# A change to a kernel

A Trainium2 kernel in raw Bass. Each change is traced through the code before it is run; then its result is given, and at the end why.

## The inputs

From the reference program:

~~~python
kernel_name = 'mk_adj_ffn_d1_adj_r2_26b363'
_drawn_inputs = setup_inputs
def setup_inputs(seed: int=0):
    np.random.seed(seed)
    _w = jnp.asarray
    def _rec_inputs():
        import jax
        import jax.numpy as jnp
        _gk = jax.random.key(seed)
        x = -0.0005207 + 1.001 * jax.random.normal(jax.random.fold_in(_gk, 1), (32, 256, 256), jnp.float32)
        _a = jax.random.bernoulli(jax.random.fold_in(_gk, 2), 0.015625, (32, 256, 256))
        adj = _a.astype(jnp.int32)
        return (x, adj)
    x, adj = _rec_inputs()
    def _L0_gnn_setup():
        import jax, jax.numpy as jnp
        import numpy as np
        NEG_INF = -1e+30
        NEG_SLOPE = 0.2
        key = jax.random.key(seed)
        k1, k2, k3, k4, k5 = jax.random.split(key, 5)
        B, N, D, H = (2, 1024, 256, 8)
        k = D // H
        return {'x': jax.random.normal(k1, (B, N, D), dtype=jnp.float32), 'A': jax.random.randint(k2, (B, N, N), 0, 2, dtype=jnp.int32), 'W_proj': jax.random.normal(k3, (D, D), dtype=jnp.float32) * (1.0 / np.sqrt(D)), 'W_att': jax.random.normal(k4, (H, 2 * k), dtype=jnp.float32) * (1.0 / np.sqrt(2 * k)), 'b_att': jax.random.normal(k5, (H,), dtype=jnp.float32) * 0.01}
    _L0_gnn_all = _L0_gnn_setup()
    _L0_gnn_in = {k: v for k, v in _L0_gnn_all.items() if k in ('W_proj', 'W_att', 'b_att')}
    del _L0_gnn_all
    def _L0_ffn_setup():
        import jax, jax.numpy as jnp
        import numpy as np
        B, C, IN_LEN, OUT_LEN, E, TOP_K, N_I = (1, 4096, 256, 256, 8, 2, 16)
        key = jax.random.key(seed)
        ks = jax.random.split(key, 8)
        w = lambda k, shape, sc=0.02: jax.random.normal(k, shape, dtype=jnp.float32) * sc
        return {'x': jax.random.normal(ks[0], (B, C, IN_LEN), dtype=jnp.float32), 'Ins_tk': jax.random.normal(ks[1], (B, N_I, OUT_LEN), dtype=jnp.float32), 'gate_w': w(ks[2], (IN_LEN, E)), 'expert_w': w(ks[3], (E, IN_LEN, OUT_LEN)), 'expert_b': jnp.zeros((E, OUT_LEN), dtype=jnp.float32), 'gamma_w': w(ks[4], (E, OUT_LEN)), 'beta_w': w(ks[5], (E, OUT_LEN, OUT_LEN)), 'rmod_w': w(ks[6], (OUT_LEN, E))}
    _L0_ffn_all = _L0_ffn_setup()
    _L0_ffn_in = {k: v for k, v in _L0_ffn_all.items() if k in ('Ins_tk', 'gate_w', 'expert_w', 'expert_b', 'gamma_w', 'beta_w', 'rmod_w')}
    del _L0_ffn_all
    return {'x': x, 'adj': adj, 'L0_gnn_W_proj': _L0_gnn_in['W_proj'], 'L0_gnn_W_att': _L0_gnn_in['W_att'], 'L0_gnn_b_att': _L0_gnn_in['b_att'], 'L0_ffn_Ins_tk': _L0_ffn_in['Ins_tk'], 'L0_ffn_gate_w': _L0_ffn_in['gate_w'], 'L0_ffn_expert_w': _L0_ffn_in['expert_w'], 'L0_ffn_expert_b': _L0_ffn_in['expert_b'], 'L0_ffn_gamma_w': _L0_ffn_in['gamma_w'], 'L0_ffn_beta_w': _L0_ffn_in['beta_w'], 'L0_ffn_rmod_w': _L0_ffn_in['rmod_w']}
def setup_inputs(seed=0):
    import zlib
    import numpy as np
    out = dict(_drawn_inputs(seed))
    spreads = {'L0_ffn_expert_b': (0.0, 0.8)}
    factors = {'L0_gnn_b_att': 22.269,
     'L0_ffn_Ins_tk': 2.781,
     'L0_ffn_gate_w': 3.451,
     'L0_ffn_expert_w': 8.0,
     'L0_ffn_gamma_w': 8.0,
     'L0_ffn_beta_w': 2.882,
     'L0_ffn_rmod_w': 6.505}
    for name, (base, spread) in spreads.items():
        noise = np.random.default_rng([zlib.crc32(name.encode()), seed]).standard_normal(out[name].shape)
        drawn = base * np.exp(spread * noise) if base else spread * noise
        out[name] = jnp.asarray(drawn.astype(out[name].dtype))
    for name, factor in factors.items():
        out[name] = (out[name] * factor).astype(out[name].dtype)
    return out
~~~

## The kernel

This version passes the check below. Parts that the changes do not touch are left out, as marked.

~~~python
from contextlib import ExitStack
import concourse.bass as bass
from concourse import mybir
F32 = mybir.dt.float32
F32R = mybir.dt.float32r
BF16 = mybir.dt.bfloat16
I32 = mybir.dt.int32
ALU = mybir.AluOpType
ACT = mybir.ActivationFunctionType
AX = mybir.AxisListType
P = 128
EPS = 1e-5
SLOPE = 0.2
MASKED = -1e30
SENTINEL = -3e38
BOUND = 30.0
AR = 2
RING = 8
PARTS = 3
LAG = 5
FILL = 4
def program(nc, x, adj, W_proj, W_att, b_att, ins_tk, gate_w, expert_w, expert_b, gamma_t, beta_w, rmod_w, out):
    G, N, D = x.shape
    H, two_k = W_att.shape
    KH = two_k // 2
    E = gate_w.shape[1]
    NI = ins_tk.shape[1]
    T = N // P
    K = D // P
    HA = 2 * H
    X1 = KH + 1
    assert T == 2 and K == 2 and H * KH == D and D == N and E == 8 and G % 2 == 0
    row_dram = nc.dram_tensor("row_dram", [2, H * N], F32, kind="Internal").ap()
    with ExitStack() as ctx:
        def sb(name, shape, dt=F32):
            return ctx.enter_context(nc.sbuf_tensor(name, shape, dt))
        def bank(name, n=1):
            return ctx.enter_context(nc.psum_tensor(name, [P, 512] if n == 1 else [P, n, 512], F32))
        def sem(name):
            return ctx.enter_context(nc.semaphore(name))
# ... lines 41 to 60 left out
        Q = big[:, :, :, :].rearrange("p k e d -> p (k e d)").bitcast(BF16).rearrange("p (b u h i) -> p b u h i", b=2, u=T, h=H)
# ... lines 62 to 83 left out
        V = Vr[0:E, :]
# ... lines 85 to 89 left out
        xn = sb("xn", [P, T, D])
# ... lines 91 to 107 left out
        arow = sb("arow", [H, N])
# ... lines 109 to 148 left out
        bT, bX, bS = bank("bT"), bank("bX"), bank("bS")
# ... lines 150 to 153 left out
        names = """id_zero id_one eye16 consts w_in att_in small_in exp_in beta_in watt_prod watt_sum wp_hi wp_lo
            insm_mm insm_sb mod_mm mod_sb diag gate_hi gate_lo exp_scaled exp_hi exp_lo bet_mm v_raw v_hi v_lo v_sel v_sb
            wsq_d wsq_mm bnd_max bnd_ok flag_d x_in adj_in"""
        fast_names = """a_stats a_mv a_var a_rstd a_xn a_xT a_hi a_lo a_xp a_ev a_src a_beta a_mb a_mT a_mneg a_rT a_row
            row_out abc_in b_q b_thr b_t b_rho b_xe b_p0 b_r b_p1 b_p2 b_sum b_S b_Sb
            r_mm r_t0 r_n r_e r_ds r_rd r_o r_z r_x1
            c_stats c_mv c_var c_rstd c_xn c_xT c_hi c_lo c_lT c_lTs c_lb c_lg c_m8 c_vals c_lgm c_rep c_sel c_ex c_sum
            c_rec c_es c_cmb c_ch c_cl c_c3 c_cT c_cTs
            d_mm d_dve d_act d_link d_pool f_fin f_out"""
        slow_names = """stats_d mv_d vare_d rstd_d xn_d xT_mm xTh_d xTl_d xp_mm xh_d asrc_d adst_d mask1 mask2
# ... lines 164 to 169 left out
        def held(eng, name, value, const=("id_one", 2)):
            if isinstance(value, int):
                eng.wait_ge(s[name], value)
            else:
                register = eng.to_reg(value)
                eng.wait_ge(s[const[0]], const[1])
                eng.wait_ge(s[name], register)
        def fast_path(eng):
            eng.wait_ge(s["flag_d"], 1)
            return eng.value_load(flag[0:1, 0:1], min_val=0, max_val=1)
        def iterations(eng, body, end=G):
            def graphs(it):
                return [it - i if 0 <= it - i < G else None for i in range(LAG + 1)]
            for it in range(LAG + 1):
                body(it % 2, *graphs(it))
            with eng.Fori(LAG + 1, end, 2) as it:
                body(0, *(it - i for i in range(LAG + 1)))
                body(1, *(it + 1 - i for i in range(LAG + 1)))
            for it in range(end, G + LAG):
                body(it % 2, *graphs(it))
        def following(a):
            return None if a is None or (isinstance(a, int) and a + 1 == G) else a + 1
        block = ctx.enter_context(nc.Block())
        @block.sync
        def _(sp):
            def load_x(g, slot):
                sp.dma_start(x_all[:, slot], x[g].rearrange("(p t) d -> p t d", t=T)).then_inc(s["x_in"], 16)
            def load_adj(g, slot):
                sp.dma_start(adj_ring[:, slot], adj[g].rearrange("(p t) n -> p t n", t=T)).then_inc(s["adj_in"], 16)
            sp.dma_start(Wp[:, :, 0:D], W_proj.rearrange("(k p) o -> p k o", p=P)).then_inc(s["w_in"], 16)
            sp.dma_start(Watt[:, :, :, :].rearrange("p h c k -> p (h c k)"),
                         W_att.rearrange("h k -> (h k)").partition_broadcast(P)).then_inc(s["att_in"], 16)
            sp.dma_start(batt[:, :], b_att.partition_broadcast(P)).then_inc(s["att_in"], 16)
            load_x(0, 0)
            load_adj(0, 0)
            load_x(1, 1)
            sp.dma_start(insr[:, :], ins_tk[0]).then_inc(s["small_in"], 16)
            sp.dma_start(gate[:, :, :], gate_w.rearrange("(k p) e -> p k e", p=P)).then_inc(s["small_in"], 16)
            sp.dma_start(rmod[:, :, :], rmod_w.rearrange("(k p) e -> p k e", p=P)).then_inc(s["small_in"], 16)
            sp.dma_start(gammaT[:, :, :], gamma_t.rearrange("(k p) e -> p k e", p=P)).then_inc(s["small_in"], 16)
            sp.dma_start(expb[:, :], expert_b).then_inc(s["small_in"], 16)
            for k in range(K):
                sp.dma_start(big[:, k], expert_w[:, k * P:(k + 1) * P].rearrange("e p d -> p e d")).then_inc(s["exp_in"], 16)
            for k in range(K):
                sp.dma_start(beta_sb[:, k], beta_w[:, k * P:(k + 1) * P].rearrange("e p d -> p e d")).then_inc(s["beta_in"], 16)
            def body(par, a, b, r, c, d, f):
                if a is not None and not (isinstance(a, int) and a + 2 >= G):
                    sp.wait_ge(s["x_in"], (a + 2) * 16)
                    load_x(a + 2, (a + 2) % RING)
                if a is not None and not (isinstance(a, int) and a + 1 == G):
                    sp.wait_ge(s["adj_in"], (a + 1) * 16)
                    if not isinstance(a, int) or a >= 1:
                        sp.wait_ge(s["a_mb"], a)
                    load_adj(a + 1, 1 - par)
                if a is not None:
                    sp.wait_ge(s["a_row"], a + 1)
                    sp.dma_start(row_dram[par].rearrange("(h i) -> h i", h=H), arow[:, :]).then_inc(s["row_out"], 16)
                    sp.wait_ge(s["row_out"], (a + 1) * 16)
                    sp.dma_start(abc[:, par], row_dram[par].partition_broadcast(P)).then_inc(s["abc_in"], 16)
                if f is not None:
                    sp.wait_ge(s["f_fin"], f + 1)
                    sp.dma_start(out[f].rearrange("(p t) d -> p t d", t=T), acc2[:, 1 - par]).then_inc(s["f_out"], 16)
            with sp.If(fast_path(sp) == 1):
                iterations(sp, body, G - 4)
                sp.wait_ge(s["f_out"], G * 16)
            with sp.Else():
                sp.sem_inc(s["out_d"], 16)
                sp.wait_ge(s["bet_mm"], 1)
                for first, last in ((1, AR), (AR, G)):
                    with sp.Fori(first, last) as g:
                        if first == AR:
                            sp.wait_ge(s["x_in"], g * 16)
                            load_x(g, g)
                        sp.wait_ge(s["w_in"], 16)
                        sp.wait_ge(s["adj_in"], g * 16)
                        if first == AR:
                            sp.wait_ge(s["mask1"], (g - AR + 1) * T)
                        load_adj(g, g % AR)
                with sp.Fori(0, G) as g:
                    sp.wait_ge(s["e_acc"], (g + 1) * T * E)
                    sp.dma_start(out[g].rearrange("(p t) d -> p t d", t=T), acc[:, :, :]).then_inc(s["out_d"], 16)
                sp.wait_ge(s["out_d"], (G + 1) * 16)
        @block.gpsimd
        def _(pool):
# ... lines 254 to 274 left out
            def rsqrt(pre, g, m, v, o):
                held(pool, pre + "_mv", (g + 1) * T)
                pool.tensor_scalar(v[:, :], m[:, :, 1], EPS, 1.0, ALU.add, ALU.mult).then_inc(s[pre + "_var"], 1)
                pool.wait_ge(s[pre + "_var"], g + 1)
                pool.tensor_tensor(o[:, :], v[:, :], mhalf[:, :], ALU.pow).then_inc(s[pre + "_rstd"], 1)
            def expert_scaled():
                pool.wait_ge(s["exp_in"], 16 * K)
                pool.wait_ge(s["mod_sb"], 3)
                for half in range(2):
                    es = slice(half * E // 2, (half + 1) * E // 2)
                    pool.tensor_tensor(big[:, :, es, :], big[:, :, es, :],
                                       gam_all[:, es].unsqueeze(1).unsqueeze(3).broadcast_to([P, K, E // 2, D]), ALU.mult).then_inc(s["exp_scaled"], 1)
            def fold(t, g, q):
                y = ybuf[:, 2 * t:2 * t + 2]
                pool.wait_ge(s["d_act"], g * 4 + 3 + t)
                pool.tensor_tensor(y[:, 0], y[:, 0], y[:, 1], ALU.add).then_inc(s["d_pool"], 1)
                pool.wait_ge(s["d_pool"], g * 4 + 2 * t + 1)
                pool.tensor_tensor(yfold[:, q, t, :], y[:, 0, 0, :], y[:, 0, 1, :], ALU.add).then_inc(s["d_pool"], 1)
            def body(par, a, b, r, c, d, f):
                other = 1 - par
                xe_t = xe[:, :, :, :, :].rearrange("p t h c k -> p t (h c k)")
                def weighed():
                    pool.wait_ge(s["a_ev"], (b + 1) * T)
                    pool.wait_ge(s["a_beta"], b + 1)
                    if not (isinstance(b, int) and b == 0):
                        pool.wait_ge(s["b_p2"], b)
                    pool.tensor_tensor(xe[:, :, :, :, :].rearrange("p t h c k -> p (t h) c k"),
                                       xh1[:, other].rearrange("p t h k -> p (t h) k").unsqueeze(2).broadcast_to([P, T * H, 2, X1]),
                                       beta2[:, :, :, :].rearrange("p t h c -> p (t h) c").unsqueeze(3).broadcast_to([P, T * H, 2, X1]),
                                       ALU.mult).then_inc(s["b_xe"], 1)
                def quotient(t):
                    pool.wait_ge(s["r_rd"], r * T + t + 1)
                    pool.tensor_tensor(oo[:, t, :].rearrange("p (h k) -> p h k", h=H), nn[:, t, :, 0:KH],
                                       rden[:, t, :].unsqueeze(2).broadcast_to([P, H, KH]), ALU.mult).then_inc(s["r_o"], 1)
                if b is not None:
                    weighed()
                if c is not None:
                    rsqrt("c", c, mv2, vare2, rstd2)
                if f is not None:
                    fold(1, f, other)
                if r is not None:
                    quotient(0)
                if b is not None:
                    pool.wait_ge(s["b_p0"], b + 1)
                    pool.tensor_tensor(xe_t, xe_t, xp[:, other, :, 0, :], ALU.subtract).then_inc(s["b_r"], 1)
                    if not (isinstance(b, int) and b == 0):
                        pool.wait_ge(s["b_S"], b)
                    pool.tensor_tensor(xsum[:, :, :], xh1[:, other, 0, :, 0:KH], xh1[:, other, 1, :, 0:KH], ALU.add).then_inc(s["b_sum"], 1)
                if b is not None:
                    pool.wait_ge(s["b_p1"], b + 1)
                    pool.tensor_tensor(xp[:, other, :, 2, :], xe_t, xp[:, other, :, 1, :], ALU.subtract).then_inc(s["b_p2"], 1)
                if r is not None:
                    quotient(1)
                if d is not None:
                    fold(0, d, par)
                if following(a) is not None:
                    if a is not None:
                        pool.wait_ge(s["a_xn"], (a + 1) * T)
                    rsqrt("a", following(a), mv, vare, rstd)
            with pool.If(fast_path(pool) == 1):
# ... lines 335 to 354 left out
        def _(act):
            act.preload_act_table(ACT.Exp)
            def expert_upper():
                for half in range(2):
                    es = slice(half * E // 2, (half + 1) * E // 2)
                    act.wait_ge(s["exp_scaled"], half + 1)
                    for k in range(K):
                        ins = act.activation(Weh[:, k, es, :].rearrange("p e d -> p (e d)"),
                                             big[:, k, es, :].rearrange("p e d -> p (e d)"), ACT.Copy)
                    ins.then_inc(s["exp_hi"], 1)
            def body(par, a, b, r, c, d, f):
                other = 1 - par
                def scaled(k, y):
                    if d is None:
                        return
                    q, t = (k - 1) // T, (k - 1) % T
                    act.wait_ge(s["d_mm"], d * 9 + k + 1)
                    act.wait_ge(s["c_cmb"], d + 1)
                    if not (isinstance(d, int) and d == 0):
                        act.wait_ge(s["d_pool"], (d - 1) * 4 + 2 * (t + 1))
                    for i in range(2):
                        ins = act.activation(ybuf[:, y, i, :], bE[k % 3][:, i * D:(i + 1) * D], ACT.Copy,
                                             scale=cmb2[:, par, t, 2 * q + i:2 * q + i + 1])
                    ins.then_inc(s["d_act"], 1)
                def evacuate(t):
                    act.wait_ge(s["a_xp"], a * T + t + 1)
                    act.activation(xh1[:, par, t, :, 0:KH], bX[:, 0:D].rearrange("p (h k) -> p h k", h=H), ACT.Copy)
                    act.activation(ab[:, par, t, :], bX[:, D:D + HA], ACT.Copy).then_inc(s["a_ev"], 1)
                def part(i, ready):
                    act.wait_ge(s[ready], b + 1)
                    act.activation(xp[:, other, :, i, :], xe[:, :, :, :, :].rearrange("p t h c k -> p t (h c k)"),
                                   ACT.Copy).then_inc(s[f"b_p{i}"], 1)
                def crossings(pair):
                    if b is None:
                        return
                    if pair == 0:
                        act.wait_ge(s["abc_in"], (b + 1) * 16)
                    if not (isinstance(b, int) and b == 0):
                        act.wait_ge(s["b_q"], (b - 1) * 4 + pair + 1)
                    for h in (2 * pair, 2 * pair + 1):
                        for u in range(T):
                            ins = act.activation(tb[:, u, h, :], abc[:, other, h * N:(h + 1) * N], ACT.Identity,
                                                 bias=ab[:, other, u, H + h:H + h + 1])
                    ins.then_inc(s["b_t"], 1)
                if b is not None:
                    if not (isinstance(b, int) and b < 2):
                        act.wait_ge(s["r_t0"], (b - 1) * T)
                    act.wait_ge(s["a_src"], b + 1)
# ... lines 403 to 405 left out
                if a is not None:
                    act.wait_ge(s["a_xT"], a + 1)
                    act.activation(xTh[:, :, :, :].rearrange("p k t n -> p (k t n)"), bT[:, :], ACT.Copy).then_inc(s["a_hi"], 1)
                if b is not None:
                    part(0, "b_xe")
                scaled(1, 0)
                scaled(2, 2)
                if a is not None:
                    evacuate(0)
                if c is not None:
                    act.wait_ge(s["c_xT"], c + 1)
                    act.activation(fTh[:, other].rearrange("p k t n -> p (k t n)"), bT[:, :], ACT.Copy).then_inc(s["c_hi"], 1)
                crossings(1)
                if a is not None:
                    evacuate(1)
                if b is not None:
                    part(1, "b_r")
                if c is not None:
                    act.wait_ge(s["c_lT"], c + 1)
                    act.activation(lgT[:, :], bS[0:E, 0:N], ACT.Copy).then_inc(s["c_lTs"], 1)
                if a is not None:
                    act.wait_ge(s["a_ev"], (a + 1) * T)
                    act.activation(beta2[:, :, :, 0], ab[:, par, :, H:HA], ACT.Exp)
                    act.activation(beta2[:, :, :, 1], ab[:, par, :, H:HA], ACT.Exp, scale=SLOPE).then_inc(s["a_beta"], 1)
                crossings(2)
                if c is not None:
                    act.wait_ge(s["c_lgm"], c + 1)
                    act.activation(ex[:, :, :].rearrange("p t e -> p (t e)"), lgm[:, :, :].rearrange("p t e -> p (t e)"),
                                   ACT.Exp).then_inc(s["c_ex"], 1)
                if a is not None:
                    act.wait_ge(s["a_rT"], a + 1)
                    if not (isinstance(a, int) and a == 0):
                        act.wait_ge(s["row_out"], a * 16)
                    act.activation(arow[:, :], bS[0:H, 0:N], ACT.Copy).then_inc(s["a_row"], 1)
                if b is not None:
                    act.wait_ge(s["b_S"], b + 1)
                    act.activation(sbc[:, other, :], bX[:, 0:D], ACT.Copy).then_inc(s["b_Sb"], 1)
                crossings(3)
                if a is not None:
                    act.wait_ge(s["a_mT"], a + 1)
                    act.activation(mtn[:, par].rearrange("p u i -> p (u i)"), bS[:, 0:N].bitcast(BF16), ACT.Copy,
                                   scale=-1.0).then_inc(s["a_mneg"], 1)
                scaled(5, 1)
                if c is not None:
                    act.wait_ge(s["c_cT"], c + 1)
                    act.activation(cT3[:, other].rearrange("e t n -> e (t n)"), bS[0:3 * E, 0:N], ACT.Copy).then_inc(s["c_cTs"], 1)
                scaled(8, 3)
                if isinstance(a, int) and a == 0:
                    expert_upper()
            with act.If(fast_path(act) == 1):
                iterations(act, body)
            with act.Else():
                expert_upper()
                with act.Fori(0, G) as g:
                    act.wait_ge(s["xT_mm"], g + 1)
                    act.activation(xTh[:, :, :, :].rearrange("p k t n -> p (k t n)"), pT[:, :], ACT.Copy).then_inc(s["xTh_d"], 1)
                    act.wait_ge(s["xp_mm"], (g + 1))
                    for t, bk in enumerate((pA, pB)):
                        act.activation(xh[:, t, :], bk[:, 0:D], ACT.Copy).then_inc(s["xh_d"], 1)
                    for n in range(T * H):
                        act.wait_ge(s["l_d"], g * T * H + n + 1)
                        act.activation(prob[:, :], lsc[:, :], ACT.Exp, bias=rmax[:, 3:4], accum_out=psum_row[:, :]).then_inc(s["prob_d"], 1)
                        act.wait_ge(s["pT_mm"], g * T * H + n + 1)
                        act.activation(probT[:, :, :].rearrange("p t n -> p (t n)"), pT[:, 0:N], ACT.Copy).then_inc(s["pT_d"], 1)
                with act.Fori(0, G) as g:
                    act.wait_ge(s["fxT_mm"], g + 1)
                    act.activation(xTh[:, :, :, :].rearrange("p k t n -> p (k t n)"), pT[:, :], ACT.Copy).then_inc(s["fxTh_d"], 1)
                    for t in range(T):
                        act.wait_ge(s["nmx_d"], g * T + t + 1)
                        act.activation(ex[:, t, :], lg[:, t, 0:E], ACT.Exp, bias=nmx[:, t:t + 1], accum_out=exs[:, t:t + 1]).then_inc(s["ex_d"], 1)
                    act.wait_ge(s["cT_mm"], g + 1)
                    act.activation(cT[:, :, :].rearrange("e t n -> e (t n)"), pB[0:E, 0:N], ACT.Copy).then_inc(s["cT_d"], 1)
        @block.vector
        def _(dve):
# ... lines 480 to 508 left out
            dve.wait_ge(s["insm_mm"], 1)
            dve.tensor_copy(insm[:, :], bS[:, 0:K]).then_inc(s["insm_sb"], 1)
            dve.wait_ge(s["mod_mm"], 1)
            dve.tensor_copy(gam_all[:, :], bS[:, 16:16 + E]).then_inc(s["mod_sb"], 1)
            dve.tensor_copy(rgam[:, :], bS[:, 32:32 + E]).then_inc(s["mod_sb"], 1)
            dve.tensor_copy(gam_col[:, :], bS[0:E, 48:49]).then_inc(s["mod_sb"], 1)
            dve.wait_ge(s["mod_sb"], 3)
            dve.wait_ge(s["id_one"], 4)
# ... lines 517 to 521 left out
            def expert_lower(half):
                es = slice(half * E // 2, (half + 1) * E // 2)
                dve.wait_ge(s["exp_hi"], half + 1)
                dve.tensor_tensor(Wel[:, :, es, :], big[:, :, es, :], Weh[:, :, es, :].bitcast(F32), ALU.subtract).then_inc(s["exp_lo"], 1)
            def v_rows():
                dve.wait_ge(s["bet_mm"], 1)
                dve.tensor_copy(Vr[:, :], bE[0][0:3 * E, 0:D]).then_inc(s["v_raw"], 1)
                dve.wait_ge(s["v_raw"], 1)
                dve.tensor_copy(Vh[:, :], Vr[:, :]).then_inc(s["v_hi"], 1)
                dve.wait_ge(s["v_hi"], 1)
                dve.tensor_tensor(Vl[:, :], Vr[:, :], Vh[:, :].bitcast(F32), ALU.subtract).then_inc(s["v_lo"], 1)
                dve.wait_ge(s["v_lo"], 1)
                dve.tensor_scalar(Vl[:, :], Vl[:, :], rowsel[:, 1:2], None, ALU.mult).then_inc(s["v_sel"], 1)
                dve.wait_ge(s["v_sel"], 1)
                dve.scalar_tensor_tensor(V3[:, :], Vh[:, :].bitcast(F32), rowsel[:, 0:1], Vl[:, :], ALU.mult, ALU.add).then_inc(s["v_sb"], 1)
            def moments(t, g, ready, rows, st, pre):
                held(dve, ready, rows)
                dve.bn_stats(st[:, t, :], x_all[:, g % RING, t, :]).then_inc(s[pre + "_stats"], 1)
            def mean_variance(g, st, m, pre):
                held(dve, pre + "_stats", (g + 1) * T)
                for t in range(T):
                    dve.bn_aggr(m[:, t, :], st[:, t, :]).then_inc(s[pre + "_mv"], 1)
            def body(par, a, b, r, c, d, f):
                other = 1 - par
                def targets(pair):
                    if b is None:
                        return
                    dve.wait_ge(s["b_t"], b * 4 + pair + 1)
                    dve.wait_ge(s["b_thr"], b + 1)
                    dve.tensor_tensor(Q[:, other, :, 2 * pair:2 * pair + 2, :], tb[:, :, 2 * pair:2 * pair + 2, :],
                                      thr[:, :, :].unsqueeze(2).broadcast_to([P, T, 2, N]), ALU.is_le).then_inc(s["b_q"], 1)
                def expert(k, half, number, before):
                    if d is None:
                        return
                    q, t = (k - 1) // T, (k - 1) % T
                    if half == 0:
                        dve.wait_ge(s["d_mm"], d * 9 + k + 1)
                        dve.wait_ge(s["d_dve"], d * 5 + before)
                    else:
                        dve.wait_ge(s["d_link"], d * 4 + number - 1)
                    dve.scalar_tensor_tensor(acc2[:, par, t, :], bE[k % 3][:, half * D:(half + 1) * D],
                                             cmb2[:, par, t, 2 * q + half:2 * q + half + 1], acc2[:, par, t, :], ALU.mult,
                                             ALU.add).then_inc(s["d_dve" if half else "d_link"], 1)
                sums = bR[:, :, 0:H * X1].rearrange("p f (h c) -> p f h c", c=2 * X1)
                def scaled_sums(t):
                    if r is None:
                        return
                    dve.wait_ge(s["r_mm"], r * T + t + 1)
                    dve.wait_ge(s["b_rho"], r + 1)
                    dve.tensor_tensor(nt[:, t].rearrange("p (f h) k -> p f h k", f=2), sums[:, :, :, 0:X1],
                                      rho[:, par, t, :].rearrange("p (f h) -> p f h", f=2).unsqueeze(3).broadcast_to([P, 2, H // 2, X1]),
                                      ALU.mult).then_inc(s["r_t0"], 1)
                def row_sums(t):
                    if r is None:
                        return
                    dve.wait_ge(s["r_t0"], r * T + t + 1)
                    dve.tensor_tensor(nn[:, t].rearrange("p (f h) k -> p f h k", f=2), sums[:, :, :, X1:2 * X1],
                                      nt[:, t].rearrange("p (f h) k -> p f h k", f=2), ALU.subtract).then_inc(s["r_n"], 1)
                def empty_rows(t):
                    if r is None:
                        return
                    dve.wait_ge(s["r_n"], r * T + t + 1)
                    dve.tensor_scalar(emp[:, t, :], nn[:, t, 0, KH:X1], 0.0, None, ALU.is_equal).then_inc(s["r_e"], 1)
                def denominators(t):
                    if r is None:
                        return
                    dve.wait_ge(s["r_e"], r * T + t + 1)
                    dve.tensor_scalar(dsum[:, t, :], nn[:, t, :, KH], emp[:, t, :], None, ALU.add).then_inc(s["r_ds"], 1)
                def row_weights(t):
                    if r is None:
                        return
                    dve.wait_ge(s["r_ds"], r * T + t + 1)
                    dve.reciprocal(rden[:, t, :], dsum[:, t, :]).then_inc(s["r_rd"], 1)
                def with_mean(t):
                    if r is None:
                        return
                    dve.wait_ge(s["r_o"], r * T + t + 1)
                    dve.wait_ge(s["b_Sb"], r + 1)
                    dve.scalar_tensor_tensor(oo[:, t, :], sbc[:, par, :], emp[:, t, :], oo[:, t, :], ALU.mult, ALU.add).then_inc(s["r_z"], 1)
                def row_out(t):
                    if r is None:
                        return
                    dve.wait_ge(s["r_z"], r * T + t + 1)
                    dve.scalar_tensor_tensor(x_all[:, r % RING, t, :], oo[:, t, :], 0.0, x_all[:, r % RING, t, :], ALU.max,
                                             ALU.add).then_inc(s["r_x1"], 1)
                def normalise(t, g, to, m, rs, pre):
                    if g is None:
                        return
                    if t == 0:
                        dve.wait_ge(s[pre + "_rstd"], g + 1)
                    dve.tensor_scalar(to[:, t, :], x_all[:, g % RING, t, :], m[:, t, 0:1], rs[:, t:t + 1], ALU.subtract,
                                      ALU.mult).then_inc(s[pre + "_xn"], 1)
                def lower(g, hi, lo, pre):
                    dve.wait_ge(s[pre + "_hi"], g + 1)
                    dve.tensor_tensor(lo.rearrange("p k t n -> p (k t n)"), bT[:, :],
                                      hi.rearrange("p k t n -> p (k t n)").bitcast(F32), ALU.subtract).then_inc(s[pre + "_lo"], 1)
                def neighbour_mask():
                    dve.wait_ge(s["adj_in"], (a + 1) * 16)
                    for t in range(T):
                        ins = dve.tensor_scalar(mb[:, t], adj_ring[:, par, t, :].rearrange("p (q u) -> p u q", u=T), 0, None, ALU.is_gt)
                    ins.then_inc(s["a_mb"], 1)
                def source_terms():
                    dve.wait_ge(s["a_ev"], (a + 1) * T)
                    dve.tensor_tensor(asrc2[:, par], ab[:, par, :, 0:H], batt[:, :].unsqueeze(1).broadcast_to([P, T, H]),
                                      ALU.add).then_inc(s["a_src"], 1)
                def base():
                    dve.wait_ge(s["d_mm"], d * 9 + 1)
                    if not (isinstance(d, int) and d <= 1):
                        dve.wait_ge(s["f_out"], (d - 1) * 16)
                    dve.tensor_tensor(acc2[:, par], bE[0][:, :].rearrange("p (t d) -> p t d", t=T), x_all[:, d % RING],
                                      ALU.add).then_inc(s["d_dve"], 1)
                def router_logits():
                    if c is None:
                        return
                    dve.wait_ge(s["c_lb"], c + 1)
                    dve.tensor_tensor(lg[:, :, 0:E], bS[:, 0:T * E].rearrange("p (t e) -> p t e", t=T),
                                      rgam[:, :].unsqueeze(1).broadcast_to([P, T, E]), ALU.add).then_inc(s["c_lg"], 1)
                def best():
                    if c is None:
                        return
                    held(dve, "c_lg", c + 1)
                    for t in range(T):
                        dve.max(m8[:, t, :], lg[:, t, 0:E]).then_inc(s["c_m8"], 1)
                def shifted():
                    if c is None:
                        return
                    dve.wait_ge(s["c_m8"], (c + 1) * T)
                    dve.tensor_tensor(lgm[:, :, :], lg[:, :, 0:E], m8[:, :, 0:1].broadcast_to([P, T, E]), ALU.subtract).then_inc(s["c_lgm"], 1)
                    dve.tensor_copy(vals[:, :, 0:2], m8[:, :, 0:2]).then_inc(s["c_vals"], 1)
                def without_best():
                    if c is None:
                        return
                    held(dve, "c_vals", c + 1)
                    for t in range(T):
                        dve.match_replace(rep[:, t, 0:14], vals[:, t, :], lg[:, t, 0:14], SENTINEL).then_inc(s["c_rep"], 1)
                def selection():
                    if c is None:
                        return
                    dve.wait_ge(s["c_rep"], (c + 1) * T)
                    dve.tensor_tensor(sel[:, :, :], rep[:, :, 0:E], lg[:, :, 0:E], ALU.not_equal).then_inc(s["c_sel"], 1)
                    dve.wait_ge(s["c_ex"], c + 1)
                    dve.tensor_reduce(exs[:, :], ex[:, :, :], AX.X, ALU.add).then_inc(s["c_sum"], 1)
                    dve.wait_ge(s["c_sel"], c + 1)
                    dve.tensor_tensor(exsel[:, :, :], ex[:, :, :], sel[:, :, :], ALU.mult).then_inc(s["c_es"], 1)
                def over_sum():
                    if c is None:
                        return
                    dve.wait_ge(s["c_sum"], c + 1)
                    dve.reciprocal(rex[:, :], exs[:, :]).then_inc(s["c_rec"], 1)
                def combine():
                    if c is None:
                        return
                    dve.wait_ge(s["c_es"], c + 1)
                    dve.wait_ge(s["c_rec"], c + 1)
                    dve.tensor_tensor(cmb2[:, other], exsel[:, :, :], rex[:, :].unsqueeze(2).broadcast_to([P, T, E]),
                                      ALU.mult).then_inc(s["c_cmb"], 1)
                def weights_upper():
                    if c is None:
                        return
                    dve.wait_ge(s["c_cmb"], c + 1)
                    dve.tensor_copy(c3[:, :, 0, :].bitcast(F32R), cmb2[:, other]).then_inc(s["c_ch"], 1)
                def weights_lower():
                    if c is None:
                        return
                    dve.wait_ge(s["c_ch"], c + 1)
                    dve.tensor_tensor(c3[:, :, 1, :], cmb2[:, other], c3[:, :, 0, :], ALU.subtract).then_inc(s["c_cl"], 1)
                    dve.tensor_copy(c3[:, :, 2, :], c3[:, :, 0, :]).then_inc(s["c_c3"], 1)
                for t in range(T):
                    normalise(t, a, xn, mv, rstd, "a")
                if b is not None:
                    dve.wait_ge(s["a_mneg"], b + 1)
                    if not (isinstance(b, int) and b == 0):
                        dve.wait_ge(s["b_q"], b * 4)
                    dve.tensor_scalar(thr[:, :, :], mtn[:, other], 1.0, SENTINEL, ALU.add, ALU.mult).then_inc(s["b_thr"], 1)
# ... lines 696 to 700 left out
                if c is not None:
                    mean_variance(c, stats2, mv2, "c")
                if d is not None:
                    base()
                if a is not None:
                    lower(a, xTh[:, :, :, :], xTl[:, :, :, :], "a")
                scaled_sums(0)
                normalise(0, c, xf, mv2, rstd2, "c")
                row_sums(0)
                normalise(1, c, xf, mv2, rstd2, "c")
                empty_rows(0)
                targets(0)
                denominators(0)
                row_weights(0)
                if f is not None:
                    dve.wait_ge(s["d_pool"], (f + 1) * 4)
                    dve.wait_ge(s["d_dve"], (f + 1) * 5)
                    dve.tensor_tensor(acc2[:, other], acc2[:, other], yfold[:, other], ALU.add).then_inc(s["f_fin"], 1)
                if c is not None:
                    lower(c, fTh[:, other], fTl[:, other], "c")
                with_mean(0)
                expert(3, 0, 2, 1)
                row_out(0)
                expert(3, 1, 2, 1)
                targets(1)
                if a is not None:
                    source_terms()
                router_logits()
                expert(4, 0, 3, 1)
                best()
                expert(4, 1, 3, 1)
                shifted()
                scaled_sums(1)
                without_best()
                row_sums(1)
                selection()
                empty_rows(1)
                over_sum()
# ... lines 739 to 742 left out
                if following(a) is not None:
                    if a is not None:
                        held(dve, "a_xn", (a + 1) * T)
                    moments(0, following(a), "x_in", (following(a) + 1) * 16, stats, "a")
                weights_upper()
# ... lines 748 to 751 left out
                expert(6, 0, 4, 3)
                row_out(1)
                targets(3)
                if following(a) is not None:
# ... lines 756 to 758 left out
                expert(7, 1, 5, 2)
                if isinstance(a, int) and a == 0:
                    expert_lower(0)
                    expert_lower(1)
# ... lines 763 to 876 left out
        def _(pe):
# ... lines 878 to 910 left out
            def body(par, a, b, r, c, d, f):
                other = 1 - par
                def three(out, hi, lo, whi, wlo, first=True, last=True):
                    for k in range(K):
                        for i, (p, w) in enumerate(((hi, whi), (hi, wlo), (lo, whi))):
                            mm = pe.matmul(out, p(k), w(k), start=k == 0 and i == 0, stop=k == K - 1 and i == 2)
                    return mm
                def chunk(k):
                    if d is None:
                        return
                    freed = {0: ("d_dve", 4, 1), 1: ("d_dve", 5, 1), 2: ("d_act", 4, 1), 3: ("d_dve", 1, 0),
                             4: ("d_act", 1, 0), 5: ("d_act", 2, 0), 6: ("d_dve", 2, 0), 7: ("d_dve", 3, 0), 8: ("d_act", 3, 0)}
                    name, count, back = freed[k]
                    if not (back and isinstance(d, int) and d == 0):
                        pe.wait_ge(s[name], (d - back) * (5 if name == "d_dve" else 4) + count)
                    if k == 0:
                        if isinstance(d, int) and d == 0:
                            pe.wait_ge(s["v_sb"], 1)
                            pe.wait_ge(s["exp_lo"], 2)
                        held(pe, "c_cTs", d + 1)
                        for t in range(T):
                            mm = pe.matmul(bE[0][:, t * D:(t + 1) * D], cT3[:, par, t, :], V3[:, :], start=True, stop=True)
                    else:
                        q, t = (k - 1) // T, (k - 1) % T
                        if k == 1:
                            pe.wait_ge(s["c_lo"], d + 1)
                        mm = three(bE[k % 3][:, :], lambda j: fTh[:, par, j, t, :], lambda j: fTl[:, par, j, t, :],
                                   lambda j: Weh[:, j, 2 * q:2 * q + 2, :].rearrange("p e d -> p (e d)"),
                                   lambda j: Wel[:, j, 2 * q:2 * q + 2, :].rearrange("p e d -> p (e d)"))
                    mm.then_inc(s["d_mm"], 1)
                def neighbours(t, half):
                    if r is None:
                        return
                    if t == 0 and half == 0:
                        pe.wait_ge(s["b_q"], (r + 1) * 4)
                        pe.wait_ge(s["b_p2"], r + 1)
                    if half == 0 and not (isinstance(r, int) and r * T + t == 0):
                        pe.wait_ge(s["r_n"], r * T + t)
                    for h in range(H // 2 * half, H // 2 * (half + 1)):
                        at = h % (H // 2) * 2 * X1
                        for u in range(T):
                            for i in range(PARTS):
                                pe.matmul(bR[:, half, at:at + 2 * X1], Q[:, par, u, h, t * P:(t + 1) * P],
                                          xp[:, par, u, i, h * 2 * X1:(h + 1) * 2 * X1],
                                          start=at + u + i == 0, stop=False, skip_group_check=True)
                    for u in range(T):
                        for i in range(PARTS):
                            mm = pe.matmul(bR[:, half, 0:H * X1].rearrange("p (h c) -> p h c", c=2 * X1)[:, :, 0:X1],
                                           mtn[:, par, u, t * P:(t + 1) * P],
                                           xp[:, par, u, i, half * H * X1:(half + 1) * H * X1].rearrange("p (h c) -> p h c", c=2 * X1)[:, :, 0:X1],
                                           start=False, stop=u == T - 1 and i == PARTS - 1, skip_group_check=True)
                    if half == 1:
                        mm.then_inc(s["r_mm"], 1)
                def projection(t):
                    three(bX[:, 0:D + HA], lambda k: xTh[:, k, t, :], lambda k: xTl[:, k, t, :],
                          lambda k: Wph[:, k, :], lambda k: Wpl[:, k, :]).then_inc(s["a_xp"], 1)
                def turn(to, g, rows, ready, done):
                    pe.wait_ge(s[ready], (g + 1) * T)
                    for k in range(K):
                        for t in range(T):
                            mm = pe.transpose(to[:, (k * T + t) * P:(k * T + t + 1) * P], rows[:, t, k * P:(k + 1) * P], ident[:, :])
                    mm.then_inc(s[done], 1)
                def mask_turned():
                    pe.wait_ge(s["a_mb"], a + 1)
                    pe.wait_ge(s["a_row"], a + 1)
                    for u in range(T):
                        for t in range(T):
                            mm = pe.transpose(bS[:, 0:N].bitcast(BF16)[:, (u * T + t) * P:(u * T + t + 1) * P], mb[:, t, u, :], ident16[:, :])
                    mm.then_inc(s["a_mT"], 1)
                def logits():
                    if not (isinstance(c, int) and c == 0):
                        pe.wait_ge(s["c_cTs"], c)
                    else:
                        pe.wait_ge(s["a_mneg"], a)
                    if isinstance(c, int) and c == 0:
                        pe.wait_ge(s["gate_lo"], 1)
                    pe.wait_ge(s["c_lo"], c + 1)
                    three(bS[0:E, 0:N], lambda k: gateh[:, k, :], lambda k: gatel[:, k, :],
                          lambda k: fTh[:, other, k].rearrange("p t n -> p (t n)"),
                          lambda k: fTl[:, other, k].rearrange("p t n -> p (t n)")).then_inc(s["c_lT"], 1)
                def source_rows():
                    pe.wait_ge(s["a_src"], a + 1)
                    if c is not None:
                        held(pe, "c_lg", c + 1)
                    elif a:
                        pe.wait_ge(s["a_mneg"], a)
                    for t in range(T):
                        mm = pe.transpose(bS[0:H, t * P:(t + 1) * P], asrc2[:, par, t, :], ident[:, :])
                    mm.then_inc(s["a_rT"], 1)
                def node_mean():
                    if a is not None:
                        pe.wait_ge(s["a_ev"], (a + 1) * T)
                    pe.wait_ge(s["b_sum"], b + 1)
                    pe.matmul(bX[:, 0:D].rearrange("p (h k) -> p h k", h=H), mean_w[:, :], xsum[:, :, :],
                              start=True, stop=True).then_inc(s["b_S"], 1)
                neighbours(0, 0)
                chunk(0)
                neighbours(0, 1)
                if a is not None:
                    if c is not None and not (isinstance(c, int) and c == 0):
                        pe.wait_ge(s["c_lo"], c)
                    turn(bT, a, xn, "a_xn", "a_xT")
                chunk(1)
                chunk(2)
                if a is not None:
                    pe.wait_ge(s["a_lo"], a + 1)
                    if not (isinstance(a, int) and a <= 1):
                        pe.wait_ge(s["b_Sb"], a - 1)
                    projection(0)
                if c is not None:
                    turn(bT, c, xf, "c_xn", "c_xT")
                chunk(3)
                if a is not None:
                    pe.wait_ge(s["a_ev"], a * T + 1)
                    projection(1)
                neighbours(1, 0)
                if c is not None:
                    logits()
                chunk(4)
                if c is not None:
                    held(pe, "c_lTs", c + 1)
                    for t in range(T):
                        mm = pe.transpose(bS[:, t * E:(t + 1) * E], lgT[:, t * P:(t + 1) * P], ident[0:E, 0:E])
                    mm.then_inc(s["c_lb"], 1)
                neighbours(1, 1)
                if a is not None:
                    source_rows()
                if b is not None:
                    node_mean()
                chunk(5)
                if a is not None:
                    mask_turned()
                chunk(6)
                chunk(7)
                if c is not None:
                    if a is not None:
                        held(pe, "a_mneg", a + 1)
                    held(pe, "c_c3", c + 1)
                    for t in range(T):
                        mm = pe.transpose(bS[0:3 * E, t * P:(t + 1) * P], c3[:, t].rearrange("p a b -> p (a b)"), ident[:, :])
                    mm.then_inc(s["c_cT"], 1)
                chunk(8)
                if isinstance(a, int) and a < FILL:
                    v_rows(a)
            with pe.If(fast_path(pe) == 1):
                iterations(pe, body)
            with pe.Else():
# ... lines 1058 to 1060 left out
                with pe.Fori(0, G) as g:
                    pe.wait_ge(s["xn_d"], (g + 1) * T)
                    for k in range(K):
                        for t in range(T):
                            mm = pe.transpose(pT[:, (k * T + t) * P:(k * T + t + 1) * P], xn[:, t, k * P:(k + 1) * P], ident[:, :])
                    mm.then_inc(s["xT_mm"], 1)
                    pe.wait_ge(s["xTl_d"], g + 1)
                    for t, bk in enumerate((pA, pB)):
                        for k in range(K):
                            for i, (a, b) in enumerate(((xTh, Wph), (xTh, Wpl), (xTl, Wph))):
                                mm = pe.matmul(bk[:, 0:D + HA], a[:, k, t, :], b[:, k, :], start=k == 0 and i == 0, stop=k == K - 1 and i == 2)
                    mm.then_inc(s["xp_mm"], 1)
                    pe.wait_ge(s["adst_d"], (g + 1) * T)
# ... lines 1074 to 1121 left out
_INS = ["x", "adj", "L0_gnn_W_proj", "L0_gnn_W_att", "L0_gnn_b_att", "L0_ffn_Ins_tk", "L0_ffn_gate_w",
        "L0_ffn_expert_w", "L0_ffn_expert_b", "L0_ffn_gamma_w", "L0_ffn_beta_w", "L0_ffn_rmod_w"]
def kernel(**inputs):
# ... lines 1125 to 1129 left out
    for name in _INS:
# ... lines 1131 to 1133 left out
        args.append(nc.dram_tensor(f"in_{name}", a.shape, mybir.dt.from_np(a.dtype), kind="ExternalInput").ap())
    out = nc.dram_tensor("out", arrays["in_x"].shape, F32, kind="ExternalOutput").ap()
# ... lines 1136 to 1139 left out
~~~

## The check

Each version is built for the chip and then run in the instruction-level simulator with its race detector on. The run must end, and the outputs must be finite and agree with the reference within bounds. A version can fail by a data race, a semaphore race, a deadlock, NaN or inf, wrong values, a read of memory that it has not written, or a refusal by the build. The simulator fills memory that was never written with NaN and refuses most reads of bytes that still belong to an earlier tile.

## Change 1, to the kernel above

~~~diff
--- before.py
+++ after.py
@@ -189,6 +189,8 @@
                 body(it % 2, *graphs(it))
         def following(a):
             return None if a is None or (isinstance(a, int) and a + 1 == G) else a + 1
+        def filling(a):
+            return isinstance(a, int) and a < LAG
         block = ctx.enter_context(nc.Block())
         @block.sync
         def _(sp):
@@ -384,6 +386,11 @@
                     act.wait_ge(s[ready], b + 1)
                     act.activation(xp[:, other, :, i, :], xe[:, :, :, :, :].rearrange("p t h c k -> p t (h c k)"),
                                    ACT.Copy).then_inc(s[f"b_p{i}"], 1)
+                def source_row():
+                    act.wait_ge(s["a_rT"], a + 1)
+                    if not (isinstance(a, int) and a == 0):
+                        act.wait_ge(s["row_out"], a * 16)
+                    act.activation(arow[:, :], bS[0:H, 0:N], ACT.Copy).then_inc(s["a_row"], 1)
                 def crossings(pair):
                     if b is None:
                         return
@@ -418,6 +425,8 @@
                 crossings(1)
                 if a is not None:
                     evacuate(1)
+                if filling(a):
+                    source_row()
                 if b is not None:
                     part(1, "b_r")
                 if c is not None:
@@ -432,11 +441,8 @@
                     act.wait_ge(s["c_lgm"], c + 1)
                     act.activation(ex[:, :, :].rearrange("p t e -> p (t e)"), lgm[:, :, :].rearrange("p t e -> p (t e)"),
                                    ACT.Exp).then_inc(s["c_ex"], 1)
-                if a is not None:
-                    act.wait_ge(s["a_rT"], a + 1)
-                    if not (isinstance(a, int) and a == 0):
-                        act.wait_ge(s["row_out"], a * 16)
-                    act.activation(arow[:, :], bS[0:H, 0:N], ACT.Copy).then_inc(s["a_row"], 1)
+                if a is not None and not filling(a):
+                    source_row()
                 if b is not None:
                     act.wait_ge(s["b_S"], b + 1)
                     act.activation(sbc[:, other, :], bX[:, 0:D], ACT.Copy).then_inc(s["b_Sb"], 1)
@@ -710,6 +716,8 @@
                 normalise(1, c, xf, mv2, rstd2, "c")
                 empty_rows(0)
                 targets(0)
+                if filling(a):
+                    source_terms()
                 denominators(0)
                 row_weights(0)
                 if f is not None:
@@ -723,7 +731,7 @@
                 row_out(0)
                 expert(3, 1, 2, 1)
                 targets(1)
-                if a is not None:
+                if a is not None and not filling(a):
                     source_terms()
                 router_logits()
                 expert(4, 0, 3, 1)
@@ -970,18 +978,24 @@
                         for t in range(T):
                             mm = pe.transpose(to[:, (k * T + t) * P:(k * T + t + 1) * P], rows[:, t, k * P:(k + 1) * P], ident[:, :])
                     mm.then_inc(s[done], 1)
+                def turn_tokens():
+                    if c is not None and not (isinstance(c, int) and c == 0):
+                        pe.wait_ge(s["c_lo"], c)
+                    turn(bT, a, xn, "a_xn", "a_xT")
                 def mask_turned():
                     pe.wait_ge(s["a_mb"], a + 1)
+                    if filling(a) and c is not None:
+                        pe.wait_ge(s["c_lg"], c + 1)
                     pe.wait_ge(s["a_row"], a + 1)
                     for u in range(T):
                         for t in range(T):
                             mm = pe.transpose(bS[:, 0:N].bitcast(BF16)[:, (u * T + t) * P:(u * T + t + 1) * P], mb[:, t, u, :], ident16[:, :])
                     mm.then_inc(s["a_mT"], 1)
                 def logits():
-                    if not (isinstance(c, int) and c == 0):
+                    if filling(a):
+                        pe.wait_ge(s["a_row"], a + 1)
+                    elif not (isinstance(c, int) and c == 0):
                         pe.wait_ge(s["c_cTs"], c)
-                    else:
-                        pe.wait_ge(s["a_mneg"], a)
                     if isinstance(c, int) and c == 0:
                         pe.wait_ge(s["gate_lo"], 1)
                     pe.wait_ge(s["c_lo"], c + 1)
@@ -990,7 +1004,9 @@
                           lambda k: fTl[:, other, k].rearrange("p t n -> p (t n)")).then_inc(s["c_lT"], 1)
                 def source_rows():
                     pe.wait_ge(s["a_src"], a + 1)
-                    if c is not None:
+                    if filling(a) and c is not None and c >= 1:
+                        pe.wait_ge(s["c_cTs"], c)
+                    elif c is not None and not filling(a):
                         held(pe, "c_lg", c + 1)
                     elif a:
                         pe.wait_ge(s["a_mneg"], a)
@@ -1003,13 +1019,13 @@
                     pe.wait_ge(s["b_sum"], b + 1)
                     pe.matmul(bX[:, 0:D].rearrange("p (h k) -> p h k", h=H), mean_w[:, :], xsum[:, :, :],
                               start=True, stop=True).then_inc(s["b_S"], 1)
+                if filling(a):
+                    turn_tokens()
                 neighbours(0, 0)
                 chunk(0)
                 neighbours(0, 1)
-                if a is not None:
-                    if c is not None and not (isinstance(c, int) and c == 0):
-                        pe.wait_ge(s["c_lo"], c)
-                    turn(bT, a, xn, "a_xn", "a_xT")
+                if a is not None and not filling(a):
+                    turn_tokens()
                 chunk(1)
                 chunk(2)
                 if a is not None:
@@ -1023,6 +1039,8 @@
                 if a is not None:
                     pe.wait_ge(s["a_ev"], a * T + 1)
                     projection(1)
+                if filling(a):
+                    source_rows()
                 neighbours(1, 0)
                 if c is not None:
                     logits()
@@ -1033,7 +1051,7 @@
                         mm = pe.transpose(bS[:, t * E:(t + 1) * E], lgT[:, t * P:(t + 1) * P], ident[0:E, 0:E])
                     mm.then_inc(s["c_lb"], 1)
                 neighbours(1, 1)
-                if a is not None:
+                if a is not None and not filling(a):
                     source_rows()
                 if b is not None:
                     node_mean()
~~~

### Trace

**Step 1: the hunks, in order.**
- `filling(a)`: true for integer `a` in 0..4 (LAG = 5).
- ACT: `source_row()` wraps the read of `bS[0:H, 0:N]` into `arow` (`a_rT`, `row_out`, `a_row`).
- ACT: while filling, it runs after `evacuate(1)` and before `part(1)`. Otherwise it keeps its old place.
- DVE: `source_terms()` (`ab`, `batt`, `asrc2`, `a_ev`, `a_src`) moves, while filling, to just after `targets(0)`.
- PE: `turn_tokens()` wraps the `bT` transpose of `xn` (`c_lo`, `a_xn`, `a_xT`).
- PE `mask_turned`: extra wait on `c_lg` while filling with a `c`.
- PE `logits`: filling waits `a_row >= a+1`; the other branch waits `c_cTs >= c`; the `a_mneg` wait goes.
- PE `source_rows`: filling with c >= 1 waits `c_cTs >= c`; the `c_lg` wait applies only when not filling; else `a_mneg`.
- PE order while filling: `turn_tokens` precedes `neighbours(0, 0)`, and `source_rows` follows `projection(1)`.

**Step 2: which trips change.** `graphs(it)` gives a=it, b=it-1, r=it-2, c=it-3, d=it-4, f=it-5. Peeled trips are 0..5, and the Fori starts at 6. Filling holds for trips 0..4: c=0 at trip 3, c=1 at trip 4, d=0 at trip 4, and f is None throughout. Trip 5 (a=5, c=2) uses the old order. Register trips and drain trips give `filling` False, and `c >= 1` is reached only with integers.

**Step 3: bS writers and readers while filling.** The PE order is now `source_rows`, `logits`, the logit transposes, `mask_turned`, the `c3` transposes.
- Trip 0: `source_rows` waits `a_src >= 1`. DVE raises it after its copies of `bS` in the preamble, which it follows with `wait_ge(s["mod_sb"], 3)`.
- Trips 1 and 2: `elif a` gives `a_mneg >= 1` and `>= 2`. The last bS reader of the previous trip was the `mtn` copy, so this closes them.
- Trip 3: c=0 fails `c >= 1`, and `not filling(a)` is False, so `a_mneg >= 3` is waited for. Trip 2 had no c, so the `mtn` copy is again the last reader.
- Trip 4: c=1, `c_cTs >= 1`. Trip 3 ended with ACT copying `bS[0:3 * E, 0:N]`. Earlier readers of that trip are covered by PE's waits before its `c3` transposes.

**Step 4: can logits overwrite the source rows before ACT reads them?** PE waits `a_row >= a+1`: 4 at trip 3, 5 at trip 4. That increment sits on the `arow` copy itself. The removed `a_mneg >= 3` of trip 3 is not lost, since `source_rows` has just waited for it. Next, `held(pe, "c_lTs", c + 1)` protects the ACT read of the logits. `mask_turned` then waits `c_lg >= c+1`, the DVE read of `bS[:, 0:T * E]`. The `c3` transposes wait `a_mneg >= a+1`. At trip 5, `logits` waits `c_cTs >= 2`, while `source_rows` takes the `c_lg >= 3` branch. No two engines meet in the bank, so the collision described in the Trainium skill's PSUM page has no opening here.

**Step 5: bS accumulation state.** `three` starts with `start=k == 0 and i == 0`, and no transpose falls between its six matmuls. The clearing of a bank's bits by transposes therefore interrupts no open group.

**Step 6: bT and the earlier turn.** Are the earlier readers done? Trips 1..3 follow a trip whose only bT use was the a-side; PE waited `a_lo >= a+1` there before `projection(0)`, and `lower` itself waits for `a_hi`. Trip 4 waits `c_lo >= 1`, covering trip 3's turn of `xf`. The operand `xn` is ready by `a_xn >= (a+1)*T`.
`a_xT` no longer implies `neighbours(0, *)` and `chunk(0)` of this trip. Does ACT or DVE lean on that? ACT writes `xTh`, whose readers on PE are the previous trip's projections, earlier on PE; matmuls complete in program order (Trainium skill, TensorE page). `part(0)` writes `xp[:, other]`, last read by the previous trip's neighbours, and ACT waits `r_t0 >= (b-1)*T` for b >= 2. The current neighbours read `xp[:, par]`. `fTh[:, other]` is written only after `c_xT`. `mtn[:, par]` is written only after `a_mT`, still behind `neighbours(1, 1)`.

**Step 7: source_terms moved up.** It waits `a_ev >= (a+1)*T`, so both halves of `ab[:, par]` are written. PE last read `asrc2[:, par]` two trips ago; `a_ev` now comes from later PE projections. `batt` arrives under `att_in`; the wait for it is not among the printed lines, and the `W_att` products precede any projection. This point stays slightly unseen.

**Step 8: row_dram, arow, abc.** Could SP's earlier write of `row_dram[par]` overtake the broadcast DMA of graph a-2? That read ends at `abc_in >= (a-1)*16`. ACT's crossings for b=a-1 wait `abc_in >= a*16` at pair 0. The pair-0 call is in omitted lines 403 to 405, but the printed `crossings(1)` precedes the new `source_row`, and pair 0 has to precede pair 1 for `b_t` to count as `targets` expects. `abc[:, par]` was last read by ACT in the previous trip, before this `a_row`. `arow` is protected by `row_out >= a*16`. Crossings 2 and 3 of this trip read `abc[:, other]`, the other slot.

**Step 9: does ACT's earlier wait on a_rT deadlock?** Trip 0: PE turn, `a_lo` 1, `projection(0)`, `a_ev` 1, `projection(1)`; ACT raises `a_ev` to 2; DVE raises `a_src` to 1; PE raises `a_rT`; ACT raises `a_row`. It closes.
Trip 2 (r=0): DVE reaches `source_terms` after `targets(0)`, which needs `b_t` from pair 0, and after `scaled_sums(0)`, which needs `neighbours(0, 1)`, earlier on PE. `row_weights(0)` now follows `source_terms`. Pool's `quotient(0)` waits for it, then issues `b_r`, which ACT's `part(1)` needs; both evacuations precede `part(1)`, so there is no cycle.
Trip 4 (d=0): evacuation needs `scaled(1, 0)` and `scaled(2, 2)`, fed by chunks 1 and 2, earlier on PE. `chunk(3)` waits `d_dve >= 1` from `base()`, before `source_terms`. ACT's `c_hi` needs `c_xT`, whose `c_xn` comes from normalises before `source_terms`. `crossings(1)` needs `b_q` of the previous trip only.

**Step 10: logits and mask chain, trip 3.** PE waits `a_row` 4, which needs only Step 9's chain, then `c_lo` 1 from DVE after `source_terms`. `c_lTs` comes after ACT's `part(1)`; Pool needs no later PE work for `b_r`. `neighbours(1, 0)` waits `r_n >= r*T+1`, from `row_sums(0)`. `c_lg` follows `expert(3, ...)` (chunk 3, done at trip 4) and `targets(1)` (`crossings(1)`, before `source_row`). No later PE work is needed.

**Step 11: early turn against neighbours.** `a_xn` comes at the start of DVE's trip and needs Pool's `a_rstd` from the end of the previous trip. That rests on PE work of the previous trip (`r_mm` for `quotient(1)`), never on this trip's neighbours. `beta2` is written after `part(0)` waited `b_xe`, so Pool's read is over. `sbc[:, other]` is written after `a_rT`, which implies the previous trip's `with_mean(1)`.

**Step 12: v_rows, body and kernel, partly left out.** PE's `v_rows(a)` body and the place of `neighbour_mask` are not printed. Both keep their position relative to `mask_turned` and the trip's end.

**Step 13: weighing.** Semaphores keep their producers and counts, and no buffer or operand is new. The riskiest access is the logits matmul writing `bS` right after the moved source rows; `pe.wait_ge(s["a_row"], a + 1)` closes it, with `c_lg` in `mask_turned` closing the next overwrite. No failure was found; the forecast is a pass, with a small remainder for omitted lines.

Verdict before the run: it passes the check (chance of passing: 90 in 100).

### Result

The version passed the check.

## Why change 1 passed

A near version deadlocked:

~~~text
DeadlockException: Deadlock detected!
simulate(): machine quiescent with 14 timeline(s) still parked — deadlock:
  Core 0: PE waits for ACT, ACT waits for PE.
  The program has branches, so an instruction said to be still to come may never run.
  Core 0: PE is stuck at I-4207 (EventSemaphore, just before kernel.py:924): a_row (Sem152) is 3 and must be >= 4. ACT I-944 (Activation, kernel.py:393) would add 1, but comes 4 instructions after I-938, where ACT is stuck; 20 more instructions would add to it.
  Core 0: ACT is stuck at I-938 (Activation, kernel.py:432): c_lT (Sem184) is 0 a
~~~

From that version to this one:

~~~diff
--- before.py
+++ after.py
@@ -426,4 +426,6 @@
                 if a is not None:
                     evacuate(1)
+                if filling(a):
+                    source_row()
                 if b is not None:
                     part(1, "b_r")
@@ -435,6 +437,4 @@
                     act.activation(beta2[:, :, :, 0], ab[:, par, :, H:HA], ACT.Exp)
                     act.activation(beta2[:, :, :, 1], ab[:, par, :, H:HA], ACT.Exp, scale=SLOPE).then_inc(s["a_beta"], 1)
-                if filling(a):
-                    source_row()
                 crossings(2)
                 if c is not None:
~~~

The easiest place to break was the queue order at trip 3 (a=3, c=0), where `logits` first runs. PE now blocks there on `pe.wait_ge(s["a_row"], a + 1)`, which is `a_row >= 4`, before the matmuls that raise `c_lT`. On ACT's in-order queue, `act.wait_ge(s["c_lT"], c + 1)` must therefore come after `source_row()`. This version puts `source_row()` right after `evacuate(1)`, before `part(1, "b_r")` and the `lgT` copy. Its wait, `a_rT >= 4`, is met by `source_rows()`, which PE issues after `projection(1)` and before `logits()`. The chain then runs one way: `a_ev`, `a_src`, `a_rT`, `a_row`, `c_lT`, `c_lTs`.

The near version called `source_row()` only after the `a_beta` activations, behind the `lgT` copy. The message shows both halves: PE stuck with `a_row` at 3 needing 4, and ACT stuck at I-938 with `c_lT` at 0, while the increment to `a_row`, I-944, comes 4 instructions later. The two hunks move exactly that call.

The rule is that an engine cannot reach an increment queued behind its own unmet wait. It follows from the code's order and the message, and the Trainium skill's TensorE page gives ScalarE a strict FIFO queue.

The trace in hindsight. Steps 9 and 10 decided it. Step 9 traces `a_row` through `a_ev`, `a_src` and `a_rT`; Step 10 has PE wait for `a_row` 4 at trip 3 and places `c_lTs` after ACT's `part(1)`, hence after `source_row()`. It does not spell out the reverse order as the danger, which is the near version's fault; Step 13 ranked the `bS` overwrite highest instead.

Step 7 left the `att_in` wait unseen, Step 8 inferred the pair-0 call from left-out lines, and Step 12 rested on the unprinted `v_rows` body and place of `neighbour_mask`. The pass settles these for the simulator; behaviour on a chip is not run.

To carry over. When a producer's wait on another engine is moved or added, as with `a_row` before `logits`, check that the awaited engine issues the increment before its own wait on anything that the blocked engine produces afterwards, at the first trip where both stages are active.
